# A change to a kernel

A Trainium2 kernel in raw Bass. Each change is traced through the code before it is run; then its result is given, and at the end why.

## The inputs

The reference program's inputs, by name, type and shape:

~~~text
L0_attn_x: float32 [2, 4096, 512]
L0_attn_time_maa_x: float32 [512]
L0_attn_time_maa: float32 [4, 1, 1, 512]
L0_attn_maa_w1: float32 [128, 512]
L0_attn_maa_w2: float32 [4, 32, 512]
L0_attn_decay_w1: float32 [64, 512]
L0_attn_decay_w2: float32 [64, 512]
L0_attn_aaa_w1: float32 [16, 512]
L0_attn_aaa_w2: float32 [16, 512]
L0_attn_kkk_w1: float32 [16, 512]
L0_attn_kkk_w2: float32 [16, 512]
L0_attn_gate_w1: float32 [128, 512]
L0_attn_gate_w2: float32 [128, 512]
L0_attn_ma_w1: float32 [16, 512]
L0_attn_ma_w2: float32 [16, 512]
L0_attn_mk_w1: float32 [16, 512]
L0_attn_mk_w2: float32 [16, 512]
L0_attn_time_decay: float32 [512]
L0_attn_time_faaaa: float32 [512]
L0_attn_time_aaaaa: float32 [512]
L0_attn_time_misc_a: float32 [512]
L0_attn_time_misc_k: float32 [512]
L0_attn_Wr: float32 [512, 512]
L0_attn_Wk: float32 [512, 512]
L0_attn_Wv: float32 [512, 512]
L0_attn_Wo: float32 [512, 512]
L0_attn_ln_w: float32 [512]
L0_attn_ln_b: float32 [512]
L0_ffn_weight_q: int8 [512, 512]
L0_ffn_weight_scale: float32 [512]
L0_ffn_bias: float32 [512]
~~~

## The kernel

This version passes the check below. Parts that the changes do not touch are left out, as marked.

~~~python
from contextlib import ExitStack
import concourse.bass as bass
from concourse import mybir
F32 = mybir.dt.float32
BF16 = mybir.dt.bfloat16
I32 = mybir.dt.int32
ALU = mybir.AluOpType
ACT = mybir.ActivationFunctionType
AX = mybir.AxisListType
P = 128
HS = 32
CHUNK = 32
HALF = CHUNK // 2
TB = 64
DECAY_SCALE = -0.6065306597126334
LN_EPS = 1e-5
GN_EPS = 64e-5
KK_FLOOR = 1e-24
SIG_FLOOR = 2.0 ** -60
SS_SCALE = 2.0 ** 20
LN_SS_SCALE = 20 * 0.6931471805599453
Q_EPS = 1e-6
ROUND = 1.5 * 2.0 ** 23
ONE_WA, ONE_MA, ONE_MK = 80, 112, 48
def count(i, per_tile, k):
    return i * per_tile + k
def rwkv_ffn_kernel(nc, a, out):
    B, T, C = a["x"].shape
    KB = C // P
    QH = P // HS
    NC = TB // CHUNK
    G = KB * B * NC
    GS = KB * B
    TOK = B * TB
    W = KB * TOK
    NT = T // TB
    assert TOK == P and W == 512 and C % P == 0
    with ExitStack() as ctx:
        def sb(name, shape, dt=F32):
            return ctx.enter_context(nc.sbuf_tensor(name, shape, dt))
        def sem(name):
            return ctx.enter_context(nc.semaphore(name))
# ... lines 43 to 49 left out
        w_gate1 = sb("w_gate1", [P, KB, P])
        w_dec2 = sb("w_dec2", [P, C])
        w_wa2 = sb("w_wa2", [P, C])
        w_k2 = sb("w_k2", [P // 2, C])
        AAA, MA, KKK, MK = range(4)
        w_gate2 = sb("w_gate2", [P, C])
        maa_x, faaaa, ln_w, ln_b = (sb(n, [P, KB]) for n in ("maa_x", "faaaa", "ln_w", "ln_b"))
        maa = sb("maa", [P, 4, KB])
        ffn_scale, ffn_bias = sb("ffn_scale", [P, C]), sb("ffn_bias", [P, C])
        ident = sb("ident", [P, P])
        ident_bf = sb("ident_bf", [P, P], BF16)
        ident32 = sb("ident32", [P, HS])
        faaaa_T = sb("faaaa_T", [P, KB, HS])
        mask_b = sb("mask_b", [P, 2, CHUNK])
        mask_k = sb("mask_k", [P, 2, CHUNK])
        mask_half = sb("mask_half", [P, CHUNK])
        ident_half = sb("ident_half", [P, HALF])
        chunk_reset = sb("chunk_reset", [P, W], BF16)
        one_wa, one_k = sb("one_wa", [P, 1]), sb("one_k", [P, 1])
        minus_half = sb("minus_half", [P, 1])
        gn_eps = sb("gn_eps", [P, 1])
        ss_shift = sb("ss_shift", [P, 1])
        sig_floor = sb("sig_floor", [P, 1])
        parity = sb("parity", [P, 2])
        xin = sb("xin", [P, C])
        bn1, mv1, rs1 = sb("bn1", [P, 6]), sb("mv1", [P, 2]), sb("rs1", [P, 2])
        shift1 = sb("shift1", [P, 1])
        xn = sb("xn", [P, C])
        xT = sb("xT", [P, KB, B, TB + 1])
        xx = sb("xx", [P, KB, B, TB])
        mix = sb("mix", [P, KB, B, TB])
        lo = sb("lo", [P, TOK])
        XWA, XK, XV, XRG = range(4)
        xm = [sb(f"xm_{n}", [P, KB, B, TB]) for n in ("wa", "k", "v", "rg")]
        hid = [sb("hid_wa", [P, TOK]), sb("hid_k", [P // 2, TOK]), sb("hid_g", [P, TOK])]
        z = sb("z", [P, W])
        sig = sb("sig", [P, W])
        lnsig = sb("lnsig", [P, W])
        cum = sb("cum", [P, W])
        ga, gma, gmk = sb("ga", [P, W]), sb("gma", [P, W]), sb("gmk", [P, W])
        kraw, kk, sq, rn = (sb(n, [P, W]) for n in ("kraw", "kk", "sq", "rn"))
        kmod = sb("kmod", [P, G, CHUNK])
        kept = sb("kept", [P, W])
        pdec = sb("pdec", [P, G, CHUNK + 1])
        pinv = sb("pinv", [P, G, CHUNK + 1])
        kkp = sb("kkp", [P, G, CHUNK])
        kss = sb("kss", [P, G])
        r_raw = sb("r_raw", [P, G, CHUNK])
        val = sb("val", [P, W])
# ... lines 99 to 102 left out
        def in_spare(groups):
            lo_, hi_ = spare_used[0], spare_used[0] + groups * HS
            assert hi_ <= KB * C * 2
            spare_used[0] = hi_
            return spare[:, lo_:hi_].rearrange("p (g t) -> p g t", t=HS)
# ... lines 108 to 118 left out
        pt = in_spare(G)
        te = in_spare(G)
        bt2, kt2 = (in_spare(2 * G).rearrange("p (g h) t -> p g h t", h=2) for _ in range(2))
        tx = sb("tx", [P, G, CHUNK])
        rhs_sb = sb("rhs_sb", [P, GS, HS])
        u2 = sb("u2", [P, GS, 2, HS])
        state = [sb(f"state{n}", [P, GS, HS]) for n in range(2)]
        s_old2 = sb("s_old2", [P, GS, 2, HS])
        gate = sb("gate", [P, W])
        rkv = sb("rkv", [P, W])
        xres = sb("xres", [P, C])
        y_sb, yc, ysq = sb("y_sb", [P, W]), sb("yc", [P, W]), sb("ysq", [P, W])
        gn_var = sb("gn_var", [P, G])
        gn_rstd = sb("gn_rstd", [P, W])
        bn2, mv2, rs2 = sb("bn2", [P, 6]), sb("mv2", [P, 2]), sb("rs2", [P, 2])
        x2n = sb("x2n", [P, C])
        qs = sb("qs", [P, 3])
        q_bf = sb("q_bf", [P, C], BF16)
        qT = sb("qT", [P, KB, TOK], BF16)
        x2b = sb("x2b", [P, C])
        o_sb = sb("o_sb", [P, C])
        fb = [ctx.enter_context(nc.psum_tensor(f"bank{n}", [P, 512], F32)) for n in range(4)]
        bank_a, bank_b = (ctx.enter_context(nc.psum_tensor(f"bank_{n}", [P, 1024], F32)) for n in "ab")
        MIX_BANK = (1, 3, 2, 0)
        (x_loaded, res_loaded, stored, mix_loaded, project_loaded, loaded, zeroed, pool_const, const_done, masks_done,
         ffn_done) = (
            sem(n) for n in ("x_loaded", "res_loaded", "stored", "mix_loaded", "project_loaded", "loaded", "zeroed",
                             "pool_const", "const_done", "masks_done", "ffn_done"))
        (p_xT, p_lo, p_xm, p_hid, p_hg, p_z, p_gates, p_k, p_v, p_r) = (
            sem(f"p_{n}") for n in "xT lo xm hid hg z gates k v r".split())
        (v_st1, v_shift1, v_xx, v_mix, v_xm, v_w, v_cum, v_kk, v_sqT, v_kss, v_ss, v_rn, v_kkn, v_a, v_b,
         v_wm, v_k, v_q) = (
            sem(f"v_{n}") for n in
            "st1 shift1 xx mix xm w cum kk sqT kss ss rn kkn a b wm k q".split())
        (a_xn, a_carry, a_xT, a_lo, a_hid, a_hg, a_z, a_sig, a_a, a_ma, a_mk, a_k, a_sq, a_lnsig, a_p, a_pinv,
         a_lnss, a_rn, a_ew, a_v, a_r) = (
            sem(f"a_{n}") for n in
            "xn carry xT lo hid hg z sig a ma mk k sq lnsig p pinv lnss rn ew v r".split())
        g_rs1, g_xm, g_keep, g_kp, g_kz, g_kkp = (sem(f"g_{n}") for n in "rs1 xm keep kp kz kkp".split())
        (p_sb, p_sk, p_pw, p_t4, p_t, p_rhs, p_u, p_s, p_g) = (
            sem(f"p_{n}") for n in "sb sk pw t4 t rhs u s g".split())
        (v_pl, v_vraw, v_vsum, v_vT, v_qkT, v_rk, v_blT, v_klT, v_pm, v_km, v_e, v_ptT, v_sums, v_te, v_t4, v_tx,
         v_teT, v_t, v_rhs, v_state, v_rkv) = (
            sem(f"v_{n}") for n in
            "pl vraw vsum vT qkT rk blT klT pm km e ptT sums te t4 tx teT t rhs state rkv".split())
        a_pw, a_u, a_y, a_g, a_b2, a_k2, a_vT2 = (sem(f"a_{n}") for n in "pw u y g b2 k2 vT2".split())
        g_qk, g_qkf, g_rkv = (sem(f"g_{n}") for n in "qk qkf rkv".split())
        sold = sem("sold")
        p_o, p_qT, p_ffn = (sem(f"p_{n}") for n in "o qT ffn".split())
        (v_ysqT, v_yvar, v_yrs, v_z1, v_yg, v_x2, v_st2, v_x2n, v_qs, v_q1, v_q2, v_ffn) = (
            sem(f"v_{n}") for n in "ysqT yvar yrs z1 yg x2 st2 x2n qs q1 q2 ffn".split())
        a_ysq, a_lnv, a_rstd, a_affine, a_qT = (sem(f"a_{n}") for n in "ysq lnv rstd affine qT".split())
        g_z3, g_rs2, g_x2b, g_out = (sem(f"g_{n}") for n in "z3 rs2 x2b out".split())
        x_tiles = a["x"].rearrange("b (n t) c -> n b t c", t=TB)
        out_tiles = out.rearrange("b (n t) c -> n b t c", t=TB)
        def rows(name):
            return a[name].rearrange("(k p) n -> p k n", p=P)
        R1 = a["decay_w1"].shape[1]
        R2 = a["aaa_w1"].shape[1]
        RG = a["maa_w2"].shape[1]
        LIN = 64
# ... lines 180 to 202 left out
        other_loads = [
# ... lines 204 to 206 left out
             a["weight_q"].bitcast(I32).rearrange("(k p) n -> p k n", p=P)),
            (ffn_scale[:], a["weight_scale"].partition_broadcast(P)),
            (ffn_bias[:], a["bias"].partition_broadcast(P)),
            (w_o[:], rows("Wo")),
        ]
        MIX_LOADED = 16 * (len(mix_loads) + len(mix_padded_loads))
        PROJECT_LOADED = 16 * len(project_loads)
        LOADED = 16 * len(other_loads)
        block = ctx.enter_context(nc.Block())
        def quad(h):
            return slice(HS * h, HS * h + HS)
        def two_heads(h):
            return slice(2 * HS * h, 2 * HS * h + 2 * HS)
        def pairs(bank):
            return bank[:].rearrange("p (g j t) -> p g j t", j=2, t=CHUNK)
        RHS, OUT, NEW, SOL = range(4)
        def step_bank(c):
            return (bank_b, bank_a)[c]
        def step_part(c, part):
            return step_bank(c)[:].rearrange("p (g j t) -> p g j t", j=4, t=CHUNK)[:, :, part, :]
        POWERS = 3
        @block.sync
        def _(sp):
            def load_x(i):
                sp.wait_ge(a_xn, count(i, 1, 0))
                for b in range(B):
                    sp.dma_start(xin[b * TB:(b + 1) * TB, :], x_tiles[i, b]).then_inc(x_loaded, 16)
            def load_residual(m):
                sp.wait_ge(stored, count(m, 32, 0))
                sp.wait_ge(g_x2b, count(m, 1, 0))
                sp.wait_ge(v_x2n, count(m, 1, 0))
                for b in range(B):
                    sp.dma_start(xres[b * TB:(b + 1) * TB, :], x_tiles[m, b]).then_inc(res_loaded, 16)
            def store(m):
                sp.wait_ge(g_out, count(m, 1, 1))
                for b in range(B):
                    sp.dma_start(out_tiles[m, b], o_sb[b * TB:(b + 1) * TB, :]).then_inc(stored, 16)
            for b in range(B):
                sp.dma_start(xin[b * TB:(b + 1) * TB, :], x_tiles[0, b]).then_inc(x_loaded, 16)
            for dst, src in mix_loads:
                sp.dma_start(dst, src).then_inc(mix_loaded, 16)
            sp.wait_ge(zeroed, 2)
            for dst, src in mix_padded_loads:
                sp.dma_start(dst, src).then_inc(mix_loaded, 16)
            sp.wait_ge(zeroed, 5)
            for dst, src in project_loads:
                sp.dma_start(dst, src).then_inc(project_loaded, 16)
            for dst, src in other_loads:
                sp.dma_start(dst, src).then_inc(loaded, 16)
            for b in range(B):
                sp.dma_start(xres[b * TB:(b + 1) * TB, :], x_tiles[0, b]).then_inc(res_loaded, 16)
            for j in range(1, 4):
                load_x(j)
            for n in range(NT - 4):
                load_x(n + 4)
                store(n)
                load_residual(n + 1)
            for n in range(NT - 4, NT):
                store(n)
                if n < NT - 1:
                    load_residual(n + 1)
            sp.wait_ge(stored, 32 * NT)
        @block.gpsimd
        def _(pool):
            steps = [0]
            def then(ins):
                steps[0] += 1
                ins.then_inc(pool_const, 1)
                pool.wait_ge(pool_const, steps[0])
            def keep(t, base, per_row, per_col, compare=ALU.is_ge, fill=0.0):
                then(pool.affine_select(out=t, in_=t, compare_op=compare, fill=fill, base=base,
                                        pattern=[[per_col, t.shape[1]]], channel_multiplier=per_row))
            def constants():
                pool.memset(w_hwa[:], 0.0).then_inc(zeroed, 1)
                pool.memset(w_hk[:], 0.0).then_inc(zeroed, 1)
                for t in (w_dec2, w_wa2, w_k2):
                    pool.memset(t[:], 0.0).then_inc(zeroed, 1)
                then(pool.memset(parity[:], 1.0))
                for h in range(QH):
                    q = quad(h)
                    then(pool.memset(parity[q, 1 - h % 2:2 - h % 2], 0.0))
                for t in (ident, ident_bf, one_wa, one_k):
                    then(pool.memset(t[:], 0.0))
                then(pool.memset(minus_half[:], -0.5))
                keep(one_wa[:], -ONE_WA, 1, 0, ALU.not_equal, 1.0)
# ... lines 292 to 302 left out
                pool.memset(state[0][:], 0.0).then_inc(v_state, 1)
                pool.memset(xT[:, :, :, 0:1], 0.0).then_inc(const_done, 1)
            def masks():
                then(pool.memset(ident32[:], 0.0))
# ... lines 307 to 318 left out
                nc.gpsimd.tensor_tensor(ident_half[:], ident32[:, 0:HALF], ident32[:, HALF:],
                                        ALU.add).then_inc(pool_const, 1)
                steps[0] += 1
                pool.wait_ge(pool_const, steps[0])
                nc.gpsimd.tensor_tensor(first[:, :, 1, HALF:], ident_half[:].unsqueeze(1).to_broadcast([P, G, HALF]),
                                        ident_half[:].unsqueeze(1).to_broadcast([P, G, HALF]),
                                        ALU.mult).then_inc(pool_const, 1)
                nc.gpsimd.tensor_tensor(aq[:, :, 2, :], ident32[:].unsqueeze(1).to_broadcast([P, G, HS]),
                                        ident32[:].unsqueeze(1).to_broadcast([P, G, HS]),
                                        ALU.mult).then_inc(masks_done, 1)
            def by_chunk(t):
                return t[:].rearrange("p (g t) -> p g t", t=CHUNK)
            def mul(out_, in0, in1):
                return nc.gpsimd.tensor_tensor(out_, in0, in1, ALU.mult)
            def add(out_, in0, in1):
                return nc.gpsimd.tensor_tensor(out_, in0, in1, ALU.add)
            def norm_rstd(i):
                pool.wait_ge(v_st1, count(i, 3, 3))
                nc.gpsimd.tensor_tensor(rs1[:, 1:2], rs1[:, 0:1], minus_half[:], ALU.pow).then_inc(g_rs1, 1)
            def mixed_inputs(i, first, last):
                for n in range(first, last + 1):
                    pool.wait_ge(v_xm, count(i, 4, n + 1))
                    add(xm[n][:], xm[n][:], xT[:, :, :, 1:]).then_inc(g_xm, 1)
            def kept_keys(i):
                pool.wait_ge(v_k, count(i, 1, 0))
                pool.wait_ge(a_a, count(i, 1, 1))
                pool.wait_ge(a_ma, count(i, 1, 1))
                mul(kept[:], ga[:], gma[:]).then_inc(g_keep, 1)
# ... lines 347 to 354 left out
            def bonus(m):
                pool.wait_ge(v_q, count(m, 1, 1))
                mul(qk, aq[:, :, 1, :], kt[:]).then_inc(g_qk, 1)
            def weighted_bonus(m):
                pool.wait_ge(v_qkT, count(m, 1, 1))
                by_block = qkT[:].rearrange("p (k n) t -> p k n t", k=KB)
                mul(by_block, by_block, faaaa_T[:].unsqueeze(2).to_broadcast([P, KB, B * NC, HS])).then_inc(g_qkf, 1)
            def bonus_values(m):
                pool.wait_ge(v_rk, count(m, 1, 1))
                mul(qkT[:], vT_raw, rk[:].unsqueeze(2).to_broadcast([P, G, HS])).then_inc(g_rkv, 1)
            def decayed_state(m):
                pool.wait_ge(v_pl, count(m, 1, 1))
                pool.wait_ge(v_state, count(m, NC, 1))
                pl = plast[:].rearrange("p (g c) h -> p g c h", c=NC)[:, :, 0, :].unsqueeze(3).to_broadcast(
                    [P, GS, 2, HS])
                mul(s_old2[:], state[0][:].unsqueeze(2).to_broadcast([P, GS, 2, HS]), pl).then_inc(sold, 1)
            def add_bonus(n):
                pool.wait_ge(a_affine, count(n, 1, 1))
                add(yc[:], yc[:], rkv[:]).then_inc(g_z3, 1)
            def norm2_rstd(n):
                pool.wait_ge(v_st2, count(n, 3, 3))
                nc.gpsimd.tensor_tensor(rs2[:, 1:2], rs2[:, 0:1], minus_half[:], ALU.pow).then_inc(g_rs2, 1)
            def residual_bias(n):
                add(x2b[:], xres[:], ffn_bias[:]).then_inc(g_x2b, 1)
            def finish_rows(n):
                pool.wait_ge(g_x2b, count(n, 1, 1))
                pool.wait_ge(v_ffn, count(n, 1, 1))
                add(o_sb[:], o_sb[:], x2b[:]).then_inc(g_out, 1)
            def tile_step(i, mix=True, project=True, solve=True, finish=True):
                j, m, n = i + 1, i - 1, i - 2
                if mix:
                    norm_rstd(j)
                if project:
                    kept_keys(i)
                if solve:
                    decayed_state(m)
                    bonus(m)
                if finish:
                    add_bonus(n)
                if solve:
                    weighted_bonus(m)
                if project:
                    undecayed(i)
                if solve:
                    bonus_values(m)
                if finish:
                    norm2_rstd(n)
                    residual_bias(n)
                if mix:
                    mixed_inputs(j, XWA, XRG)
                if finish:
                    finish_rows(n)
            constants()
            tile_step(-1, project=False, solve=False, finish=False)
            masks()
            tile_step(0, solve=False, finish=False)
            pool.wait_ge(masks_done, 1)
            pool.wait_ge(loaded, LOADED)
            pool.wait_ge(ffn_done, 2)
            tile_step(1, finish=False)
            for i in range(2, NT - 1):
                tile_step(i)
            tile_step(NT - 1, mix=False)
            tile_step(NT, mix=False, project=False)
            tile_step(NT + 1, mix=False, project=False, solve=False)
        @block.scalar
        def _(act):
            def run(out_, in_, func, **kw):
                return nc.scalar.activation(out_, in_, func, **kw)
            def normalised(i):
                act.wait_ge(v_shift1, count(i, 1, 1))
                act.wait_ge(p_xT, count(i, 1, 0))
                run(xn[:], xin[:], ACT.Identity, scale=rs1[:, 1:2], bias=shift1[:]).then_inc(a_xn, 1)
            def front_transposed(i):
                act.wait_ge(g_xm, count(i, 4, 0))
                act.wait_ge(v_mix, count(i, 1, 0))
                run(xT[:, :, :, 0:1], xT[:, :, :, TB:TB + 1], ACT.Copy).then_inc(a_carry, 1)
                act.wait_ge(a_carry, count(i, 1, 1))
                act.wait_ge(p_xT, count(i, 1, 1))
                run(xT[:, :, :, 1:], fb[3][:].rearrange("p (k b t) -> p k b t", k=KB, b=B),
                    ACT.Copy).then_inc(a_xT, 1)
            def low_rank(i):
                act.wait_ge(p_lo, count(i, 1, 1))
                run(lo[:], fb[3][:, 0:TOK], ACT.Tanh).then_inc(a_lo, 1)
            def hidden(i, n):
                act.wait_ge(p_hid, count(i, 2, n + 1))
                if n == 0:
                    run(hid[0][0:LIN, :], fb[3][0:LIN, 0:TOK], ACT.Tanh)
                    run(hid[0][LIN:, :], fb[3][LIN:, 0:TOK], ACT.Identity, bias=one_wa[LIN:, :]).then_inc(a_hid, 1)
                else:
                    run(hid[1][0:HS, :], fb[2][0:HS, 0:TOK], ACT.Tanh)
                    run(hid[1][HS:, :], fb[2][HS:LIN, 0:TOK], ACT.Identity, bias=one_k[HS:LIN, :]).then_inc(a_hid, 1)
            def gate_hidden(i):
                act.wait_ge(p_hg, count(i, 1, 1))
                run(hid[2][:], fb[1][:, 0:TOK], ACT.Tanh).then_inc(a_hg, 1)
            def keys(i):
                act.wait_ge(p_k, count(i, 1, 1))
                act.wait_ge(g_kp, count(i, 1, 0))
                run(kraw[:], fb[0][:], ACT.Copy, scale=-1.0).then_inc(a_k, 1)
            def decay_gate(i):
                act.wait_ge(p_z, count(i, 1, 1))
                run(z[:], fb[0][:], ACT.Copy).then_inc(a_z, 1)
                run(sig[:], fb[0][:], ACT.Sigmoid).then_inc(a_sig, 1)
            def squares(i):
                act.wait_ge(v_kk, count(i, 1, 1))
                act.wait_ge(v_sqT, count(i, 1, 0))
                run(sq[:], kk[:], ACT.Square).then_inc(a_sq, 1)
            def a_gate(i):
                act.wait_ge(p_gates, count(i, 1, 1))
                act.wait_ge(v_b, count(i, 1, 0))
                run(ga[:], fb[0][:], ACT.Sigmoid, scale=-1.0).then_inc(a_a, 1)
            def ma_gate(i):
                act.wait_ge(p_gates, count(i, 1, 1))
                run(gma[:], fb[2][:], ACT.Sigmoid, scale=-1.0).then_inc(a_ma, 1)
            def mk_gate(i):
                act.wait_ge(p_gates, count(i, 1, 1))
                run(gmk[:], fb[3][:], ACT.Sigmoid).then_inc(a_mk, 1)
            def log_sigmoid(i):
                act.wait_ge(a_sig, count(i, 1, 1))
                act.wait_ge(v_w, count(i, 1, 0))
                run(lnsig[:], sig[:], ACT.Ln, bias=sig_floor[:]).then_inc(a_lnsig, 1)
            def log_squares(i):
                act.wait_ge(v_ss, count(i, 1, 1))
                run(kss[:], kss[:], ACT.Ln, scale=SS_SCALE).then_inc(a_lnss, 1)
            def exponentials(i):
                act.wait_ge(a_lnss, count(i, 1, 1))
                run(kss[:], kss[:], ACT.Exp, scale=-0.5, bias=ss_shift[:]).then_inc(a_rn, 1)
                act.wait_ge(v_cum, count(i, 1, 1))
                cum_c = cum[:].rearrange("p (g t) -> p g t", t=CHUNK)
                act.wait_ge(v_pl, count(i, 1, 0))
                run(pinv[:, :, 0:CHUNK], cum_c, ACT.Exp, scale=DECAY_SCALE).then_inc(a_pinv, 1)
                run(pdec[:, :, 0:CHUNK], cum_c, ACT.Exp, scale=-DECAY_SCALE).then_inc(a_p, 1)
            def key_decay(i):
                act.wait_ge(v_wm, count(i, 1, 1))
                run(z[:], z[:], ACT.Exp).then_inc(a_ew, 1)
            def queries(i):
                act.wait_ge(p_r, count(i, 1, 1))
                act.wait_ge(v_q, count(i, 1, 0))
                run(r_raw[:], fb[2][:].rearrange("p (g t) -> p g t", t=CHUNK), ACT.Copy).then_inc(a_r, 1)
            def values(i):
                act.wait_ge(p_v, count(i, 1, 1))
                act.wait_ge(v_vraw, count(i, 1, 0))
                run(val[:], fb[1][:], ACT.Copy).then_inc(a_v, 1)
            def power(m, k):
                act.wait_ge(p_pw, count(m, POWERS, k + 1))
                run(pw[:, :, 0, :], pairs(bank_a)[:, :, 0, :], ACT.Copy).then_inc(a_pw, 1)
            def by_parity(out_, in_):
                run(out_[:, :, 0, :], in_, ACT.Identity, scale=parity[:, 0:1])
                return run(out_[:, :, 1, :], in_, ACT.Identity, scale=parity[:, 1:2])
            def solution(m, c):
                act.wait_ge(p_u, count(m, NC, c + 1))
                by_parity(u2, step_part(c, SOL)).then_inc(a_u, 1)
            def removal_pairs(m):
                act.wait_ge(v_b, count(m, 1, 1))
                act.wait_ge(p_sb, count(m, 1, 0))
                by_parity(bt2, bt[:]).then_inc(a_b2, 1)
            def key_pairs(m):
                act.wait_ge(v_k, count(m, 1, 1))
                act.wait_ge(p_sk, count(m, 1, 0))
                by_parity(kt2, kt[:]).then_inc(a_k2, 1)
            def value_pairs(m):
                act.wait_ge(v_vT, count(m, 1, 1))
                act.wait_ge(p_s, count(m, NC, 0))
                by_parity(vT2, vT[:]).then_inc(a_vT2, 1)
            def outputs(m, c):
                act.wait_ge(v_state, count(m, NC, c + 2))
                act.wait_ge(v_z1, count(m, 1, 0))
                run(y_sb[:].rearrange("p (g c t) -> p g c t", c=NC, t=CHUNK)[:, :, c, :],
                    step_part(c, OUT), ACT.Copy).then_inc(a_y, 1)
            def output_gate(m):
                act.wait_ge(p_g, count(m, 1, 1))
                act.wait_ge(v_yg, count(m, 1, 0))
                run(gate[:], fb[2][:], ACT.Copy).then_inc(a_g, 1)
            def squared_heads(n):
                act.wait_ge(a_y, count(n, NC, NC))
                act.wait_ge(v_ysqT, count(n, 1, 0))
                run(ysq[:], y_sb[:], ACT.Square).then_inc(a_ysq, 1)
            def exp_tables():
                nc.scalar.preload_act_table_set("natural_log_exp_and_others")
            def log_variance(n):
                act.wait_ge(v_yvar, count(n, 1, 1))
                run(gn_var[:], gn_var[:], ACT.Ln, scale=1.0 / HS, bias=gn_eps[:]).then_inc(a_lnv, 1)
            def inverse_deviation(n):
                act.wait_ge(a_lnv, count(n, 1, 1))
                run(gn_var[:], gn_var[:], ACT.Exp, scale=-0.5).then_inc(a_rstd, 1)
            def head_affine(n):
                act.wait_ge(v_z1, count(n, 1, 1))
                for k in range(KB):
                    c = slice(k * TOK, (k + 1) * TOK)
                    ins = run(yc[:, c], yc[:, c], ACT.Identity, scale=ln_w[:, k:k + 1], bias=ln_b[:, k:k + 1])
                ins.then_inc(a_affine, 1)
            def quantised(n):
                act.wait_ge(p_qT, count(n, 1, 1))
                run(qT[:], fb[1][:].bitcast(BF16)[:, 0:W].rearrange("p (k t) -> p k t", k=KB),
                    ACT.Copy).then_inc(a_qT, 1)
            def tile_step(i, mix=True, project=True, solve=True, finish=True):
# ... lines 551 to 605 left out
                    hidden(j, 0)
                    hidden(j, 1)
                if solve:
                    outputs(m, 0)
                    outputs(m, 1)
            act.wait_ge(const_done, 1)
            tile_step(-1, project=False, solve=False, finish=False)
            tile_step(0, solve=False, finish=False)
            act.wait_ge(ffn_done, 1)
            tile_step(1, finish=False)
            for i in range(2, NT - 1):
                tile_step(i)
            tile_step(NT - 1, mix=False)
            tile_step(NT, mix=False, project=False)
            tile_step(NT + 1, mix=False, project=False, solve=False)
        @block.vector
        def _(dve):
            V = nc.vector
            def tt(out_, in0, in1, op):
                return V.tensor_tensor(out_, in0, in1, op)
            def by_chunk(t):
                return t[:].rearrange("p (g t) -> p g t", t=CHUNK)
            def norm_input(i):
                dve.wait_ge(x_loaded, count(i, 32, 32))
                V.bn_stats(bn1[:], xin[:]).then_inc(v_st1, 1)
                dve.wait_ge(v_st1, count(i, 3, 1))
                V.memset(rs1[:], 0.0)
                V.bn_aggr(mv1[:], bn1[:]).then_inc(v_st1, 1)
                dve.wait_ge(v_st1, count(i, 3, 2))
                V.tensor_scalar(rs1[:, 0:1], mv1[:, 1:2], LN_EPS, None, ALU.add).then_inc(v_st1, 1)
            def norm_shift(i):
                dve.wait_ge(g_rs1, count(i, 1, 1))
                dve.wait_ge(a_xn, count(i, 1, 0))
                V.scalar_tensor_tensor(shift1[:], mv1[:, 0:1], -1.0, rs1[:, 1:2], ALU.mult,
                                       ALU.mult).then_inc(v_shift1, 1)
            def shift_mix(i):
                dve.wait_ge(a_xT, count(i, 1, 1))
                tt(xx[:], xT[:, :, :, 0:TB], xT[:, :, :, 1:], ALU.subtract).then_inc(v_xx, 1)
                dve.wait_ge(v_xx, count(i, 1, 1))
                for k in range(KB):
                    ins = V.scalar_tensor_tensor(mix[:, k], xx[:, k], maa_x[:, k:k + 1], xT[:, k, :, 1:],
                                                 ALU.mult, ALU.add)
                ins.then_inc(v_mix, 1)
            def mixed_inputs(i, first, last):
                for n in range(first, last + 1):
                    dve.wait_ge(p_xm, count(i, 1, 1))
                    g = (1, 2, 3, 0)[n]
                    bank = fb[MIX_BANK[n]]
                    for k in range(KB):
                        ins = V.scalar_tensor_tensor(
                            xm[n][:, k], bank[:, k * TOK:(k + 1) * TOK].rearrange("p (b t) -> p b t", b=B),
                            maa[:, g, k:k + 1], xx[:, k], ALU.add, ALU.mult)
                    ins.then_inc(v_xm, 1)
            def removal_keys(i):
                dve.wait_ge(p_gates, count(i, 1, 1))
                dve.wait_ge(a_k, count(i, 1, 1))
                tt(kk[:], fb[1][:], kraw[:], ALU.subtract).then_inc(v_kk, 1)
            def decay_sums(i):
                dve.wait_ge(a_sig, count(i, 1, 1))
                V.tensor_tensor_scan(cum[:, ::-1], chunk_reset[:], sig[:, ::-1], 0.0, ALU.mult,
                                     ALU.add).then_inc(v_cum, 1)
            def key_norm(i):
                dve.wait_ge(a_sq, count(i, 1, 1))
                V.transpose(by_chunk(rn), by_chunk(sq)).then_inc(v_sqT, 1)
                dve.wait_ge(v_sqT, count(i, 1, 1))
                V.tensor_reduce(kss[:], by_chunk(rn), AX.X, ALU.add).then_inc(v_kss, 1)
                dve.wait_ge(v_kss, count(i, 1, 1))
                V.tensor_scalar(kss[:], kss[:], KK_FLOOR, None, ALU.max).then_inc(v_ss, 1)
            def key_decay(i):
                dve.wait_ge(a_lnsig, count(i, 1, 1))
                tt(z[:], z[:], lnsig[:], ALU.min).then_inc(v_w, 1)
                dve.wait_ge(v_w, count(i, 1, 1))
                dve.wait_ge(a_mk, count(i, 1, 1))
                V.scalar_tensor_tensor(z[:], z[:], -0.5, gmk[:], ALU.add, ALU.mult).then_inc(v_wm, 1)
            def removal_directions(i):
                dve.wait_ge(a_rn, count(i, 1, 1))
                V.transpose(by_chunk(rn), kss[:].unsqueeze(2).to_broadcast([P, G, CHUNK])).then_inc(v_rn, 1)
                dve.wait_ge(v_rn, count(i, 1, 1))
                tt(kk[:], kk[:], rn[:], ALU.mult).then_inc(v_kkn, 1)
            def undecayed(i):
                dve.wait_ge(g_kkp, count(i, 1, 1))
                V.scalar_tensor_tensor(bt[:], by_chunk(ga), -1.0, kkp[:], ALU.add, ALU.mult).then_inc(v_b, 1)
                dve.wait_ge(g_keep, count(i, 1, 1))
                dve.wait_ge(g_kz, count(i, 1, 1))
                V.scalar_tensor_tensor(kt[:], by_chunk(kept), -1.0, kmod[:], ALU.add, ALU.mult).then_inc(v_k, 1)
            def decayed(i):
                dve.wait_ge(v_kkn, count(i, 1, 1))
                dve.wait_ge(a_p, count(i, 1, 1))
                dve.wait_ge(p_rhs, count(i, NC, 0))
                tt(aq[:, :, 0, :], by_chunk(kk), pdec[:, :, 0:CHUNK], ALU.mult).then_inc(v_a, 1)
                dve.wait_ge(a_r, count(i, 1, 1))
                tt(aq[:, :, 1, :], r_raw[:], pdec[:, :, 1:], ALU.mult).then_inc(v_q, 1)
            def enter(m):
                dve.wait_ge(a_pinv, count(m, 1, 1))
                tt(plast[:], pinv[:, :, 0:1].to_broadcast([P, G, 2]), parity[:].unsqueeze(1).to_broadcast([P, G, 2]),
                   ALU.mult).then_inc(v_pl, 1)
            def token_major_values(m):
                dve.wait_ge(a_v, count(m, 1, 1))
                V.transpose(vT_raw, by_chunk(val)).then_inc(v_vraw, 1)
                dve.wait_ge(v_vraw, count(m, 1, 1))
                V.tensor_reduce(v_sum[:], vT_raw, AX.X, ALU.add).then_inc(v_vsum, 1)
                dve.wait_ge(v_vsum, count(m, 1, 1))
                V.scalar_tensor_tensor(vT[:], v_sum[:].unsqueeze(2).to_broadcast([P, G, HS]), -1.0 / HS, vT_raw,
                                       ALU.mult, ALU.add).then_inc(v_vT, 1)
            def token_major_keys(m):
                dve.wait_ge(v_k, count(m, 1, 1))
                V.transpose(km[:, :, 2, :], kt[:]).then_inc(v_klT, 1)
                V.transpose(first[:, :, 3, :], bt[:]).then_inc(v_blT, 1)
            def scores_b(m):
                dve.wait_ge(p_sb, count(m, 1, 1))
                tt(first[:, :, 0:3:2, :], pairs(bank_a), mask_b[:].unsqueeze(1).to_broadcast([P, G, 2, CHUNK]),
                   ALU.mult).then_inc(v_pm, 1)
                tt(first[:, :, 1, 0:HALF], pairs(bank_a)[:, :, 0, HALF:],
                   mask_half[:, 0:HALF].unsqueeze(1).to_broadcast([P, G, HALF]), ALU.mult).then_inc(v_e, 1)
                dve.wait_ge(v_pm, count(m, 1, 1))
                V.transpose(pt, first[:, :, 0, :]).then_inc(v_ptT, 1)
            def scores_k(m):
                dve.wait_ge(p_sk, count(m, 1, 1))
                tt(km[:, :, 0:2, :], pairs(bank_b), mask_k[:].unsqueeze(1).to_broadcast([P, G, 2, CHUNK]),
                   ALU.mult).then_inc(v_km, 1)
            def power(m, k):
                dve.wait_ge(p_pw, count(m, POWERS, k + 1))
                dve.wait_ge(a_pw, count(m, POWERS, k + 1))
                V.transpose(pt, pairs(bank_a)[:, :, 0, :]).then_inc(v_ptT, 1)
                before = first if k == 0 else pw
                tt(pw[:, :, 1, :], pairs(bank_a)[:, :, 1, :], before[:, :, 1, :], ALU.add).then_inc(v_sums, 1)
            def half_inverse(m):
                dve.wait_ge(p_t4, count(m, 1, 1))
                tt(te[:, :, HALF:], bank_a[:, 0:G * CHUNK].rearrange("p (g t) -> p g t", t=CHUNK)[:, :, 0:HALF],
                   pw[:, :, 1, 0:HALF], ALU.add).then_inc(v_te, 1)
                tt(pw[:, :, 1, HALF:], bank_a[:, 0:G * CHUNK].rearrange("p (g t) -> p g t", t=CHUNK)[:, :, HALF:],
                   pw[:, :, 1, HALF:], ALU.add).then_inc(v_t4, 1)
                dve.wait_ge(v_te, count(m, 1, 1))
                V.transpose(pt, te).then_inc(v_teT, 1)
                dve.wait_ge(v_t4, count(m, 1, 1))
                tt(tx[:].rearrange("p g (a t) -> p g a t", a=2),
                   pw[:, :, 1, HALF:].unsqueeze(2).to_broadcast([P, G, 2, HALF]),
                   mask_half[:].rearrange("p (a t) -> p a t", a=2).unsqueeze(1).to_broadcast([P, G, 2, HALF]),
                   ALU.mult).then_inc(v_tx, 1)
            def inverse(m):
                dve.wait_ge(p_t, count(m, 1, 1))
                dve.wait_ge(v_tx, count(m, 1, 1))
                tt(tx[:, :, HALF:], bank_a[:, 0:G * HALF].rearrange("p (g t) -> p g t", t=HALF), tx[:, :, HALF:],
                   ALU.add).then_inc(v_t, 1)
            def right_hand_sides(m, c):
                dve.wait_ge(p_rhs, count(m, NC, c + 1))
                V.transpose(rhs_sb[:], step_part(c, RHS)).then_inc(v_rhs, 1)
            def update_state(m, c):
                dve.wait_ge(p_s, count(m, NC, c + 1))
                V.transpose(state[(c + 1) % 2][:], step_part(c, NEW)).then_inc(v_state, 1)
            def decayed_state(m):
                dve.wait_ge(v_state, count(m, NC, 2))
                pl = plast[:].rearrange("p (g c) h -> p g c h", c=NC)[:, :, 1, :].unsqueeze(3).to_broadcast(
                    [P, GS, 2, HS])
                tt(s_old2[:], state[1][:].unsqueeze(2).to_broadcast([P, GS, 2, HS]), pl, ALU.mult).then_inc(sold, 1)
            def bonus_sums(m):
                dve.wait_ge(g_qkf, count(m, 1, 1))
                V.tensor_reduce(rk[:], qkT[:], AX.X, ALU.add).then_inc(v_rk, 1)
            def bonus_rows(m):
                dve.wait_ge(g_qk, count(m, 1, 1))
                V.transpose(qkT[:], qk).then_inc(v_qkT, 1)
            def bonus(m):
                dve.wait_ge(g_rkv, count(m, 1, 1))
                dve.wait_ge(g_z3, count(m, 1, 0))
                V.transpose(by_chunk(rkv), qkT[:]).then_inc(v_rkv, 1)
            def head_variance(n):
                dve.wait_ge(a_ysq, count(n, 1, 1))
                V.transpose(by_chunk(gn_rstd), by_chunk(ysq)).then_inc(v_ysqT, 1)
                dve.wait_ge(v_ysqT, count(n, 1, 1))
                V.tensor_reduce(gn_var[:], by_chunk(gn_rstd), AX.X, ALU.add).then_inc(v_yvar, 1)
            def head_norm(n):
                dve.wait_ge(a_rstd, count(n, 1, 1))
                V.transpose(by_chunk(gn_rstd), gn_var[:].unsqueeze(2).to_broadcast([P, G, CHUNK])).then_inc(v_yrs, 1)
                dve.wait_ge(v_yrs, count(n, 1, 1))
                tt(yc[:], y_sb[:], gn_rstd[:], ALU.mult).then_inc(v_z1, 1)
            def gate_heads(n):
                dve.wait_ge(g_z3, count(n, 1, 1))
                dve.wait_ge(a_g, count(n, 1, 1))
                tt(yc[:], yc[:], gate[:], ALU.mult).then_inc(v_yg, 1)
            def residual(n):
                dve.wait_ge(p_o, count(n, 1, 1))
                dve.wait_ge(res_loaded, count(n, 32, 32))
                tt(xres[:], fb[0][:], xres[:], ALU.add).then_inc(v_x2, 1)
                dve.wait_ge(v_x2, count(n, 1, 1))
                V.bn_stats(bn2[:], xres[:]).then_inc(v_st2, 1)
                dve.wait_ge(v_st2, count(n, 3, 1))
                V.memset(rs2[:], 0.0)
                V.bn_aggr(mv2[:], bn2[:]).then_inc(v_st2, 1)
                dve.wait_ge(v_st2, count(n, 3, 2))
                V.tensor_scalar(rs2[:, 0:1], mv2[:, 1:2], LN_EPS, None, ALU.add).then_inc(v_st2, 1)
            def quantiser(n):
                dve.wait_ge(g_rs2, count(n, 1, 1))
                V.tensor_scalar(x2n[:], xres[:], mv2[:, 0:1], rs2[:, 1:2], ALU.subtract, ALU.mult).then_inc(v_x2n, 1)
                dve.wait_ge(v_x2n, count(n, 1, 1))
                V.tensor_reduce(qs[:, 0:1], x2n[:], AX.X, ALU.max, apply_absolute_value=True).then_inc(v_qs, 1)
                dve.wait_ge(v_qs, count(n, 3, 1))
                V.tensor_scalar(qs[:, 1:2], qs[:, 0:1], Q_EPS, 1.0 / 127.0, ALU.max, ALU.mult).then_inc(v_qs, 1)
                dve.wait_ge(v_qs, count(n, 3, 2))
                V.reciprocal(qs[:, 2:3], qs[:, 1:2]).then_inc(v_qs, 1)
            def quantised_rows(n):
                dve.wait_ge(v_qs, count(n, 3, 3))
                V.tensor_scalar(x2n[:], x2n[:], qs[:, 2:3], ROUND, ALU.mult, ALU.add).then_inc(v_q1, 1)
                dve.wait_ge(v_q1, count(n, 1, 1))
                V.tensor_scalar(q_bf[:], x2n[:], ROUND, 127.0, ALU.subtract, ALU.min).then_inc(v_q2, 1)
            def feed_forward(n):
                dve.wait_ge(p_ffn, count(n, 1, 1))
                V.scalar_tensor_tensor(o_sb[:], fb[1][:], qs[:, 1:2], ffn_scale[:], ALU.mult,
                                       ALU.mult).then_inc(v_ffn, 1)
            def tile_step(i, mix=True, project=True, solve=True, finish=True):
                j, m, n = i + 1, i - 1, i - 2
                if mix:
                    norm_input(j)
                if solve:
                    scores_b(m)
                if finish:
                    head_variance(n)
                if project:
                    removal_keys(i)
                if solve:
                    token_major_values(m)
                    enter(m)
                    power(m, 0)
                if project:
                    key_norm(i)
                if mix:
                    norm_shift(j)
                if solve:
                    token_major_keys(m)
                if finish:
                    head_norm(n)
                if solve:
# ... lines 837 to 881 left out
                if finish:
                    feed_forward(n)
            dve.wait_ge(const_done, 1)
            dve.wait_ge(mix_loaded, MIX_LOADED)
            tile_step(-1, project=False, solve=False, finish=False)
            tile_step(0, solve=False, finish=False)
            dve.wait_ge(loaded, LOADED)
            V.tensor_copy(w_ffn[:], w_ffn_int[:, :, :, 0]).then_inc(ffn_done, 1)
            dve.wait_ge(ffn_done, 1)
            V.memset(te, 0.0)
            V.transpose(faaaa_T[:], faaaa[:].unsqueeze(2).to_broadcast([P, KB, HS])).then_inc(ffn_done, 1)
            dve.wait_ge(masks_done, 1)
            tile_step(1, finish=False)
            for i in range(2, NT - 1):
# ... lines 896 to 900 left out
        def _(pe):
            mm = nc.tensor.matmul
            def full(bank, weights, x, blocks, n=TOK):
                for o in blocks:
                    for k in range(KB):
                        ins = mm(bank[:, o * n:(o + 1) * n], weights[:, k, o * P:(o + 1) * P],
                                 x[:, k].rearrange("p b t -> p (b t)"), start=(k == 0), stop=(k == KB - 1))
                return ins
            def second(bank, weights, hidden, blocks):
                for o in blocks:
                    ins = mm(bank[:, o * TOK:(o + 1) * TOK], weights[:, o * P:(o + 1) * P], hidden[:],
                             start=True, stop=True)
                return ins
            def systems(groups):
                return [(n, g, quad(h)) for n, g in groups for h in range(QH)]
            ALL = systems([(g, g) for g in range(G)])
            def head_pairs(groups):
                return [(n, g, two_heads(h)) for n, g in groups for h in range(QH // 2)]
            def step_systems(c):
                return systems([(j, j * NC + c) for j in range(GS)])
            def step_pairs(c):
                return head_pairs([(j, j * NC + c) for j in range(GS)])
            def both(t):
                return t.rearrange("p h t -> p (h t)")
            def transposed_input(i):
                pe.wait_ge(a_xn, count(i, 1, 1))
                pe.wait_ge(a_mk, count(i, 1, 0))
                for k in range(KB):
                    ins = nc.tensor.transpose(fb[3][:, k * TOK:(k + 1) * TOK], xn[:, k * P:(k + 1) * P], ident[:])
                ins.then_inc(p_xT, 1)
            def low_rank(i):
                pe.wait_ge(v_mix, count(i, 1, 1))
                full(fb[3], w_maa1, mix, [0]).then_inc(p_lo, 1)
            def mixed_inputs(i):
# ... lines 935 to 940 left out
                if i >= 3:
                    pe.wait_ge(v_x2, count(i - 3, 1, 1))
                for o in range(KB):
                    for n in (XWA, XK, XV, XRG):
# ... lines 945 to 948 left out
            def hidden(i, n):
                x, w = ((xm[XWA], w_hwa), (xm[XK], w_hk))[n]
                pe.wait_ge(g_xm, count(i, 4, n + 1))
                pe.wait_ge(v_xm, count(i, 4, n + 2))
                full(fb[(3, 2)[n]], w, x, [0]).then_inc(p_hid, 1)
            def keys(i, blocks):
                if blocks[0] == 0:
                    pe.wait_ge(g_xm, count(i, 4, XK + 1))
                    pe.wait_ge(v_xm, count(i, 4, XRG + 1))
                ins = full(fb[0], w_k, xm[XK], blocks)
                if blocks[-1] == KB - 1:
                    ins.then_inc(p_k, 1)
# ... lines 961 to 974 left out
            def decay_gate(i):
                pe.wait_ge(a_a, count(i, 1, 1))
                second(fb[0], w_dec2, hid[0], range(KB)).then_inc(p_z, 1)
            def queries(i, blocks):
                if blocks[0] == 0:
                    pe.wait_ge(g_xm, count(i, 4, XRG + 1))
                    pe.wait_ge(a_ma, count(i, 1, 1))
                ins = full(fb[2], w_r, xm[XRG], blocks)
                if blocks[-1] == KB - 1:
                    ins.then_inc(p_r, 1)
            def gate_hidden(i):
                pe.wait_ge(a_v, count(i, 1, 1))
                full(fb[1], w_gate1, xm[XRG], [0]).then_inc(p_hg, 1)
            def values(i, blocks):
                if blocks[0] == 0:
                    pe.wait_ge(g_xm, count(i, 4, XV + 1))
                    pe.wait_ge(v_kk, count(i, 1, 1))
                ins = full(fb[1], w_v, xm[XV], blocks)
                if blocks[-1] == KB - 1:
                    ins.then_inc(p_v, 1)
            def output_gate(m):
                pe.wait_ge(a_hg, count(m, 1, 1))
                pe.wait_ge(a_r, min(count(m + 1, 1, 1), NT))
                second(fb[2], w_gate2, hid[2], range(KB)).then_inc(p_g, 1)
            def scores(bank, keys_):
                for n, g, q in head_pairs([(g, g) for g in range(G)]):
                    ins = mm(bank[q, 64 * n:64 * n + 64], both(keys_[q, g]),
                             both(aq[q, g, 0:2]), start=True, stop=True)
                return ins
            def scores_b(m):
                pe.wait_ge(v_q, count(m, 1, 1))
                pe.wait_ge(a_b2, count(m, 1, 1))
                pe.wait_ge(a_y, count(m, NC, 0))
                scores(bank_a, bt2).then_inc(p_sb, 1)
            def scores_k(m):
                pe.wait_ge(a_k2, count(m, 1, 1))
                scores(bank_b, kt2).then_inc(p_sk, 1)
# ... lines 1012 to 1022 left out
            def half_inverse(m):
                pe.wait_ge(v_sums, count(m, POWERS, POWERS))
                pe.wait_ge(v_ptT, count(m, POWERS + 1, POWERS + 1))
                for n, g, q in ALL:
                    ins = mm(bank_a[q, CHUNK * n:CHUNK * (n + 1)], pt[q, g, :], pw[q, g, 1, :], start=True, stop=True)
                ins.then_inc(p_t4, 1)
            def inverse(m):
                pe.wait_ge(v_teT, count(m, 1, 1))
                pe.wait_ge(v_t4, count(m, 1, 1))
                for n, g, q in ALL:
                    ins = mm(bank_a[q, HALF * n:HALF * (n + 1)], pt[q, g, :], pw[q, g, 1, HALF:], start=True, stop=True)
                ins.then_inc(p_t, 1)
# ... lines 1035 to 1070 left out
            def project_out(n, blocks):
                if blocks[0] == 0:
                    pe.wait_ge(v_yg, count(n, 1, 1))
                    pe.wait_ge(a_sig, min(count(n + 2, 1, 1), NT))
                for k in blocks:
                    ins = mm(fb[0][:], yc[:, k * TOK:(k + 1) * TOK], w_o[:, k, :], start=(k == 0), stop=(k == KB - 1))
                if blocks[-1] == KB - 1:
                    ins.then_inc(p_o, 1)
            def quantised(n):
                pe.wait_ge(v_q2, count(n, 1, 1))
                pe.wait_ge(v_xm, min(count(n + 3, 4, XWA + 1), 4 * NT))
                pe.wait_ge(a_hg, min(count(n + 2, 1, 1), NT))
                for k in range(KB):
                    ins = nc.tensor.transpose(fb[1][:].bitcast(BF16)[:, k * TOK:(k + 1) * TOK],
                                              q_bf[:, k * P:(k + 1) * P], ident_bf[:])
                ins.then_inc(p_qT, 1)
            def feed_forward(n):
                pe.wait_ge(a_qT, count(n, 1, 1))
                for k in range(KB):
                    ins = mm(fb[1][:], qT[:, k, :], w_ffn[:, k, :], start=(k == 0), stop=(k == KB - 1))
                ins.then_inc(p_ffn, 1)
            def tile_step(i, mix=True, project=True, solve=True, finish=True):
# ... lines 1093 to 1156 left out
                if finish:
                    feed_forward(n)
            pe.wait_ge(const_done, 1)
            pe.wait_ge(mix_loaded, MIX_LOADED)
            tile_step(-1, project=False, solve=False, finish=False)
            pe.wait_ge(project_loaded, PROJECT_LOADED)
            tile_step(0, solve=False, finish=False)
            pe.wait_ge(loaded, LOADED)
            pe.wait_ge(ffn_done, 1)
            tile_step(1, finish=False)
# ... lines 1167 to 1171 left out
def kernel(**inputs):
# ... lines 1173 to 1175 left out
    def turned(v):
        return np.ascontiguousarray(np.asarray(v).T)
    def by_channel(v):
        v = np.asarray(v)
        v = v.reshape(*v.shape[:-1], v.shape[-1] // P, P)
        return np.ascontiguousarray(np.moveaxis(v, -1, 0))
# ... lines 1182 to 1196 left out
    for n, v in laid.items():
        arrays[f"in_{n}"] = v
        args[n] = nc.dram_tensor(f"in_{n}", v.shape, mybir.dt.from_np(v.dtype), kind="ExternalInput").ap()
    out = nc.dram_tensor("out", laid["x"].shape, F32, kind="ExternalOutput").ap()
# ... lines 1201 to 1204 left out
~~~

## The check

Each version is built for the chip and then run in the instruction-level simulator with its race detector on. The run must end, and the outputs must be finite and agree with the reference within bounds. A version can fail by a data race, a semaphore race, a deadlock, NaN or inf, wrong values, a read of memory that it has not written, or a refusal by the build. The simulator fills memory that was never written with NaN and refuses most reads of bytes that still belong to an earlier tile. The race detector takes semaphore waits and drains, with what follows from them, as order. Queue order serves between TensorE's matmuls and transposes, except in the row-tile case below; on another engine it does not order a compute instruction's write after an earlier compute instruction's read, whatever the distance. It also counts as data races, when nothing orders them, two engines on one PSUM bank and 32-partition quadrant, reads included; two matmuls from different row tiles of one tiling mode into one bank and quadrant; and two Pool instructions in which different Q7 cores both read or both write the same 16 partitions, the cores being counted from each operand's start partition. A wait on an engine's compute instruction covers its earlier compute instructions. Most reads of SBUF or PSUM bytes last written under another tensor's name are refused, padding included.

## Change 1, to the kernel above

~~~diff
--- before.py
+++ after.py
@@ -71,7 +71,8 @@
         ss_shift = sb("ss_shift", [P, 1])
         sig_floor = sb("sig_floor", [P, 1])
         parity = sb("parity", [P, 2])
-        xin = sb("xin", [P, C])
+        XRING = 4
+        xin = [sb(f"xin{n}", [P, C]) for n in range(XRING)]
         bn1, mv1, rs1 = sb("bn1", [P, 6]), sb("mv1", [P, 2]), sb("rs1", [P, 2])
         shift1 = sb("shift1", [P, 1])
         xn = sb("xn", [P, C])
@@ -140,9 +141,9 @@
         fb = [ctx.enter_context(nc.psum_tensor(f"bank{n}", [P, 512], F32)) for n in range(4)]
         bank_a, bank_b = (ctx.enter_context(nc.psum_tensor(f"bank_{n}", [P, 1024], F32)) for n in "ab")
         MIX_BANK = (1, 3, 2, 0)
-        (x_loaded, res_loaded, stored, mix_loaded, project_loaded, loaded, zeroed, pool_const, const_done, masks_done,
+        (x_loaded, stored, mix_loaded, project_loaded, loaded, zeroed, pool_const, const_done, masks_done,
          ffn_done) = (
-            sem(n) for n in ("x_loaded", "res_loaded", "stored", "mix_loaded", "project_loaded", "loaded", "zeroed",
+            sem(n) for n in ("x_loaded", "stored", "mix_loaded", "project_loaded", "loaded", "zeroed",
                              "pool_const", "const_done", "masks_done", "ffn_done"))
         (p_xT, p_lo, p_xm, p_hid, p_hg, p_z, p_gates, p_k, p_v, p_r) = (
             sem(f"p_{n}") for n in "xT lo xm hid hg z gates k v r".split())
@@ -228,21 +229,17 @@
         @block.sync
         def _(sp):
             def load_x(i):
-                sp.wait_ge(a_xn, count(i, 1, 0))
+                sp.wait_ge(x_loaded, count(i, 32, 0))
+                if i >= XRING:
+                    sp.wait_ge(v_x2, count(i - XRING, 1, 1))
                 for b in range(B):
-                    sp.dma_start(xin[b * TB:(b + 1) * TB, :], x_tiles[i, b]).then_inc(x_loaded, 16)
-            def load_residual(m):
-                sp.wait_ge(stored, count(m, 32, 0))
-                sp.wait_ge(g_x2b, count(m, 1, 0))
-                sp.wait_ge(v_x2n, count(m, 1, 0))
-                for b in range(B):
-                    sp.dma_start(xres[b * TB:(b + 1) * TB, :], x_tiles[m, b]).then_inc(res_loaded, 16)
+                    sp.dma_start(xin[i % XRING][b * TB:(b + 1) * TB, :], x_tiles[i, b]).then_inc(x_loaded, 16)
             def store(m):
                 sp.wait_ge(g_out, count(m, 1, 1))
                 for b in range(B):
                     sp.dma_start(out_tiles[m, b], o_sb[b * TB:(b + 1) * TB, :]).then_inc(stored, 16)
             for b in range(B):
-                sp.dma_start(xin[b * TB:(b + 1) * TB, :], x_tiles[0, b]).then_inc(x_loaded, 16)
+                sp.dma_start(xin[0][b * TB:(b + 1) * TB, :], x_tiles[0, b]).then_inc(x_loaded, 16)
             for dst, src in mix_loads:
                 sp.dma_start(dst, src).then_inc(mix_loaded, 16)
             sp.wait_ge(zeroed, 2)
@@ -253,18 +250,13 @@
                 sp.dma_start(dst, src).then_inc(project_loaded, 16)
             for dst, src in other_loads:
                 sp.dma_start(dst, src).then_inc(loaded, 16)
-            for b in range(B):
-                sp.dma_start(xres[b * TB:(b + 1) * TB, :], x_tiles[0, b]).then_inc(res_loaded, 16)
-            for j in range(1, 4):
+            for j in range(1, XRING):
                 load_x(j)
-            for n in range(NT - 4):
-                load_x(n + 4)
+            for n in range(NT - XRING):
+                load_x(n + XRING)
                 store(n)
-                load_residual(n + 1)
-            for n in range(NT - 4, NT):
+            for n in range(NT - XRING, NT):
                 store(n)
-                if n < NT - 1:
-                    load_residual(n + 1)
             sp.wait_ge(stored, 32 * NT)
         @block.gpsimd
         def _(pool):
@@ -424,7 +416,7 @@
             def normalised(i):
                 act.wait_ge(v_shift1, count(i, 1, 1))
                 act.wait_ge(p_xT, count(i, 1, 0))
-                run(xn[:], xin[:], ACT.Identity, scale=rs1[:, 1:2], bias=shift1[:]).then_inc(a_xn, 1)
+                run(xn[:], xin[i % XRING][:], ACT.Identity, scale=rs1[:, 1:2], bias=shift1[:]).then_inc(a_xn, 1)
             def front_transposed(i):
                 act.wait_ge(g_xm, count(i, 4, 0))
                 act.wait_ge(v_mix, count(i, 1, 0))
@@ -627,7 +619,7 @@
                 return t[:].rearrange("p (g t) -> p g t", t=CHUNK)
             def norm_input(i):
                 dve.wait_ge(x_loaded, count(i, 32, 32))
-                V.bn_stats(bn1[:], xin[:]).then_inc(v_st1, 1)
+                V.bn_stats(bn1[:], xin[i % XRING][:]).then_inc(v_st1, 1)
                 dve.wait_ge(v_st1, count(i, 3, 1))
                 V.memset(rs1[:], 0.0)
                 V.bn_aggr(mv1[:], bn1[:]).then_inc(v_st1, 1)
@@ -784,8 +776,9 @@
                 tt(yc[:], yc[:], gate[:], ALU.mult).then_inc(v_yg, 1)
             def residual(n):
                 dve.wait_ge(p_o, count(n, 1, 1))
-                dve.wait_ge(res_loaded, count(n, 32, 32))
-                tt(xres[:], fb[0][:], xres[:], ALU.add).then_inc(v_x2, 1)
+                dve.wait_ge(g_x2b, count(n, 1, 0))
+                dve.wait_ge(v_x2n, count(n, 1, 0))
+                tt(xres[:], fb[0][:], xin[n % XRING][:], ALU.add).then_inc(v_x2, 1)
                 dve.wait_ge(v_x2, count(n, 1, 1))
                 V.bn_stats(bn2[:], xres[:]).then_inc(v_st2, 1)
                 dve.wait_ge(v_st2, count(n, 3, 1))
~~~

### Trace

1. The diff, hunk by hunk.
   - `xin` becomes a ring of `XRING = 4` tensors `xin0..xin3`, each [P, C] fp32.
   - The semaphore `res_loaded` is dropped from the tuple and from the name list.
   - `load_x(i)` now waits `x_loaded >= 32*i` and, for i >= 4, `v_x2 >= i-3`. It writes `xin[i % 4]`. `load_residual` is removed, and `store` is unchanged.
   - The prologue load targets `xin[0]`.
   - The first residual load and the `load_residual` calls leave the SP loops.
   - `normalised` and `norm_input` read `xin[i % XRING]`.
   - `residual(n)` drops the `res_loaded` wait, adds waits `g_x2b >= n` and `v_x2n >= n`, and adds `fb[0]` to `xin[n % 4]` into `xres`.

2. Space and names. `W == 512` with `TOK == 128` gives KB = 4 and C = 512, so one buffer is 2 KiB per partition and the growth is 6 KiB. The total cannot be formed, since lines 43 to 49, 99 to 102 and 108 to 118 are left out. The tuple loses one target and one name, leaving ten on each side. No printed line still uses `res_loaded`.

3. Operands of the new add. `tt(xres[:], fb[0][:], xin[n % XRING][:], ALU.add)` has one PSUM input, one SBUF input and an fp32 SBUF output, all starting at partition 0. The Trainium skill allows at most one PSUM tensor input to a VectorE instruction, and this has exactly one.

4. Is `x_loaded` met by the right increments? Tile 0 brings it to 32. `load_x(1)` waits 32, then adds 32; `load_x(2)` waits 64; `load_x(3)` waits 96. `norm_input(i)` waits 32*(i+1), and load i+1 is issued only once that value is reached, so no later load can fill the count. Closed by `sp.wait_ge(x_loaded, count(i, 32, 0))`.

5. Does the ring deadlock?
   - `load_x(4)` waits `v_x2 >= 1`, which `residual(0)` gives in step 2. `norm_input(4)` is in step 3.
   - In general `norm_input(i+1)` in step i needs `v_x2` of tile i-3, from step i-1.
   - SP order is load 4, store 0, load 5, store 1. `store(0)` needs `g_out >= 1`, which Pool gives in step 2, and load 5 is needed in step 4.
   - The last trips store NT-4 to NT-1 with no load. No cycle appears.

6. Is slot reuse ordered? Load 4 overwrites `xin[0]`. Its readers are `bn_stats(0)` and the add of `residual(0)` on VectorE, and `normalised(0)` on ScalarE. `v_x2 >= 1` covers both VectorE reads. For the ScalarE read, `residual(0)` waits `p_o`, and TensorE earlier waited `a_xn >= 1` in `transposed_input(0)`. The ScalarE read is therefore covered too.
   The data read by `residual(n)` was awaited on the same engine by `norm_input(n)`.

7. Is the write of `xres` by VectorE ordered after the old readers? For n = 1 these are `bn_stats(bn2)`, the quantiser's `x2n` instruction and Pool's `add(x2b[:], xres[:], ffn_bias[:])`. `v_x2n >= 1` covers the first two, and `g_x2b >= 1` covers the third. Closed by the two new waits in `residual`.

8. Which waits left with `load_residual(m)`? There were three: `stored >= 32*m`, `g_x2b >= m` and `v_x2n >= m`. The last two reappear in `residual`. The first does not. The only remaining printed wait on `stored` is the closing `sp.wait_ge(stored, 32 * NT)`.
   What did it order? Formerly `stored` 32 at m = 1 led to `res_loaded` 64, then to `residual(1)`, then to everything after it on VectorE and on Pool behind `v_st2`. Among the buffers that hung on that chain are `x2b` and `o_sb`.

9. `x2b`: `finish_rows(0)` reads it and `residual_bias(1)` rewrites it, both on Pool, where queue order does not order a write after an earlier read. Is another path left? Pool runs `finish_rows(0)` at the end of step 2 and `add_bonus(1)` in step 3. `gate_heads(1)` waits `g_z3 >= 2`, which covers the earlier Pool work. `v_yg` then leads to `p_o`, `residual(1)` and `v_st2`, and `norm2_rstd(1)` waits `v_st2 >= 6` before `residual_bias(1)`. This one holds.

10. `o_sb` against Pool: `feed_forward(1)` on VectorE writes `o_sb`, and `finish_rows(0)` reads and writes it. The same `g_z3 >= 2` puts the Pool add before it.

11. `o_sb` against the store: `sp.dma_start(out_tiles[m, b], o_sb[b * TB:(b + 1) * TB, :]).then_inc(stored, 16)` reads `o_sb` for m = 0 once `g_out >= 1`. `feed_forward(1)` in step 3 executes `dve.wait_ge(p_ffn, count(n, 1, 1))`, i.e. `p_ffn >= 2`, then writes all of `o_sb`. Does anything behind `p_ffn` imply that store 0 has finished?
    - `p_ffn` rests on `a_qT`, `p_qT`, `v_q2`, the quantiser and `residual(1)`. The printed `residual(1)` waits `p_o`, `g_x2b` and `v_x2n`, all increments from compute engines.
    - The one link from SP to the compute engines after start-up is `x_loaded`. By step 3 VectorE has waited `x_loaded >= 160`, for load 4. SP issues load 4 before `store(0)`, so it says nothing of that store.
    - The Trainium skill states that completion is not FIFO per issuing engine, and that the completion semaphore is the order available.
    - `g_out >= 1` orders the start of the store after Pool's add, not its end before VectorE's write.
    So the DMA's read of `o_sb` and VectorE's write for tile 1 have nothing between them. The printed code puts no later barrier there either, and the pair recurs for every n from 1 to NT-1.

12. Could a left-out line close it? VectorE's `tile_step` is partly left out (lines 837 to 881), as are parts of ScalarE's and TensorE's `tile_step`. All printed waits on `stored` are on SP, and the printed `feed_forward` has none. An unseen wait is not assumed. In time the store would probably finish long before a tile period passes, so the values would probably be right; the detector takes order from waits, not from elapsed time.

13. Weighing. Ring reuse, the semaphore counts, `xres` and `x2b` close. The removed `stored` wait leaves a write after a DMA read on `o_sb`, unordered on every schedule and first met at tile 1. No deadlock, unwritten read or build refusal is seen before it. The forecast is a data race between `store(0)` and `feed_forward(1)` on `o_sb`.

Verdict before the run: it fails with a data race (chance of passing: 6 in 100).

### Result

The version failed with a data race.

~~~text
RaceCondition: Single-core race (core 0)
WRITE(o_sb) without proper synchronization with prior op READ(o_sb) that updates stored to 16, but this WRITE only waited on stored >= 0. The prior op is SDMA packets on HWDGE queue of SP (qSPDynamicHW) engines 0,1,2,3,4,5,6,7,8,9,10,11,12,13,14,15 (#43 on engine 0).
Prior Instruction I-103 :  SP DMACopy wait:S[g_out]>=1 out=[dt.float32@out_set:[[512, 64], [1, 512]]] in=[dt.float32@o_sb_set:[[512, 64], [1, 512]]] queue=qSPDynamicHW mode=Copy oob_is_err=True cce_op=AluOpType.bypass single_packet=False ant_dge_precooked=False  update:S[stored]+=16
Current Instruction I-10208 : DVE TensorScalarPtr wait:S[p_ffn]>=2 out=[dt.float32@o_sb_set:[[512, 128], [1, 512]]] in=[dt.float32@bank1_set:[[512, 128], [1, 512]], dt.float32@qs_set+1:[[3, 128], [1, 1]], dt.float32@ffn_scale_set:[[512, 128], [1, 512]]] op0=AluOpType.mult reverse0=False op1=AluOpType.mult reverse1=False apply_transpose=False is_tensor_scalar_addr=False is_scalar_tensor_tensor=True is_tensor_tensor_scan=False negate_second_output=False  update:S[v_ffn]++1
~~~

## Trying a fix

Step 11 found this fault: instruction I-103 is the read of `o_sb` by `store(0)`, which raises `stored` by 16, and I-10208 is the write by `feed_forward(1)`, behind `p_ffn` >= 2 and only `stored` >= 0. The write needs both stores' full 32.

~~~diff
--- before.py
+++ after.py
@@ -803,4 +803,5 @@
             def feed_forward(n):
                 dve.wait_ge(p_ffn, count(n, 1, 1))
+                dve.wait_ge(stored, count(n, 32, 0))
                 V.scalar_tensor_tensor(o_sb[:], fb[1][:], qs[:, 1:2], ffn_scale[:], ALU.mult,
                                        ALU.mult).then_inc(v_ffn, 1)
~~~

The wait demands 32n, so every earlier store has finished reading `o_sb`. Store n cannot fill that count, because it needs `g_out`, which follows `v_ffn` of tile n. SP issues store n-1 after a load that needs only `v_x2` >= n, so no cycle appears. The old load also ordered `rs1` behind `a_xn`; `a_xT` in `shift_mix` likely replaces that, though the step order is left out. That is the main remaining risk. Chance of passing: 91 in 100.

The patched version passed the check.

The run confirms that both 16-counts of the previous store, awaited in `feed_forward`, close the race, and that no second fault showed in the simulator; the patched version was not run on a chip. It cures the fault and keeps the whole change. The load that SP issues before store n-1 waits not only on `v_x2` but also on `x_loaded`, which earlier loads alone fill, so that wait makes no cycle either. The forecast's `a_xT` path for `rs1` rests on left-out step order.

## Why change 1 failed

A VectorE write needs an order, here a path of semaphore waits, from the end of an earlier DMA's read of the same bytes; the check's statement says what counts as order, and the Trainium skill's DMA page names the completion semaphore as that end. Before the change, `load_residual` waited on `stored`, and `res_loaded` carried the order to VectorE.

On a chip the hazard is real, but harm needs the store to outlast most of a tile step (not run).

The trace in hindsight. The trace's conclusion on the race holds. Step 11 decided it; its list behind `p_ffn` does not name the `v_xm` and `a_hg` waits of TensorE's `quantised`, which are compute increments too. Steps 9 and 10 hold, and so does the count of 160.

The trace did not weigh the wait on `a_xn` that `load_x` lost, which had also ordered the memset of `rs1` behind `normalised`.

The patched version adds one wait and passes, which settles the doubts about ring reuse, `xres`, `x2b`, space and deadlock for this check. Step 12 assumed that no left-out line waits on `stored` before the write; the message bears that out. Its remark that the store would probably finish in time stays open (not run).

To carry over. When a load is deleted, list every wait that stood before it and find what else relied on it: here a wait guarding a residual load also protected the output buffer `o_sb` from being overwritten while its store still read it.
